# A change to a kernel

A Trainium2 kernel in Tile for eight cores. Each change is traced through the code before it is run; then its result is given, and at the end why.

## The reference

~~~python
import numpy as np
import jax
import jax.numpy as jnp
def _softmax(x, axis=-1):
    return jax.nn.softmax(x, axis=axis)
def _gelu(x):
    return jax.nn.gelu(x, approximate=True)
def _silu(x):
    return jax.nn.silu(x)
def _sigmoid(x):
    return jax.nn.sigmoid(x)
def _layernorm(x, axis=-1, eps=1e-05):
    m = jnp.mean(x, axis=axis, keepdims=True)
    v = jnp.var(x, axis=axis, keepdims=True)
    return (x - m) / jnp.sqrt(v + eps)
def _scatter_add(tgt, idx, src, axis=0):
    return tgt.at[idx].add(src)
def _segment_sum(src, seg, n):
    return jax.ops.segment_sum(src, seg, n)
kernel_name = 'mk_adj_seq_d1_adj_r2_ac45ef'
def setup_float32(seed: int=0):
    np.random.seed(seed)
    _w = jnp.asarray
    def _rec_inputs():
        import jax
        import jax.numpy as jnp
        _gk = jax.random.key(0)
        x = -0.0005207 + 1.001 * jax.random.normal(jax.random.fold_in(_gk, 1), (8, 2048, 128), jnp.float32)
        _w = (1.0 + jnp.arange(2048, dtype=jnp.float32)) ** (-0.5)
        _w = _w / _w.mean()
        _pij = jnp.clip(0.000976562 * _w[:, None] * _w[None, :], 0.0, 1.0)
        _a = jax.random.uniform(jax.random.fold_in(_gk, 2), (8, 2048, 2048)) < _pij
        _a = jnp.logical_or(_a, jnp.eye(2048, dtype=bool))
        _af = _a.astype(jnp.float32)
        _af = _af * jax.random.uniform(jax.random.fold_in(_gk, 3), (8, 2048, 2048), jnp.float32, 0.05, 1)
        adj = _af
        return (x, adj)
    x, adj = _rec_inputs()
    def _L0_gnn_setup():
        import jax, jax.numpy as jnp
        import numpy as np
        ALPHA = 0.2
        key = jax.random.key(0)
        ks = jax.random.split(key, 6)
        B, N, F_IN, F_OUT = (4, 2048, 128, 128)
        return {'input': jax.random.normal(ks[0], (B, N, F_IN), dtype=jnp.float32), 'adj': jax.random.uniform(ks[1], (B, N, N), dtype=jnp.float32), 'W': jax.random.normal(ks[2], (F_IN, F_OUT), dtype=jnp.float32) * (np.sqrt(2.0) / np.sqrt(F_IN)), 'a1': jax.random.normal(ks[3], (F_OUT, 1), dtype=jnp.float32) * 0.1, 'a2': jax.random.normal(ks[4], (F_OUT, 1), dtype=jnp.float32) * 0.1, 'bias': jax.random.normal(ks[5], (N, F_OUT), dtype=jnp.float32) * 0.02}
    _L0_gnn_all = _L0_gnn_setup()
    _L0_gnn_in = {k: v for k, v in _L0_gnn_all.items() if k in ('W', 'a1', 'a2', 'bias')}
    del _L0_gnn_all
    return {'x': x, 'adj': adj, 'L0_gnn_W': _L0_gnn_in['W'], 'L0_gnn_a1': _L0_gnn_in['a1'], 'L0_gnn_a2': _L0_gnn_in['a2'], 'L0_gnn_bias': _L0_gnn_in['bias']}
def reference_float32(x, adj, L0_gnn_W, L0_gnn_a1, L0_gnn_a2, L0_gnn_bias):
    import jax
    import jax.numpy as jnp
    def _L0_gnn_ref(input, adj, W, a1, a2, bias):
        import jax, jax.numpy as jnp
        import numpy as np
        ALPHA = 0.2
        h = jnp.einsum('bnf,fo->bno', input, W)
        f1 = h @ a1
        f2 = h @ a2
        e = f1 + jnp.swapaxes(f2, 1, 2)
        e = jnp.where(e >= 0, e, ALPHA * e)
        attention = jax.nn.softmax(adj * e, axis=1)
        h_prime = jnp.einsum('bij,bjo->bio', attention, h) + bias[None, :, :]
        return h_prime + input
    x = _L0_gnn_ref(x, adj, L0_gnn_W, L0_gnn_a1, L0_gnn_a2, L0_gnn_bias)
    return x
_drawn_inputs = setup_float32
def setup_float32(seed=0):
    import zlib
    import numpy as np
    out = dict(_drawn_inputs(seed))
    spreads = {}
    factors = {'L0_gnn_a1': 3.197, 'L0_gnn_a2': 2.793, 'L0_gnn_bias': 2.837}
    for name, (base, spread) in spreads.items():
        noise = np.random.default_rng([zlib.crc32(name.encode()), seed]).standard_normal(out[name].shape)
        drawn = base * np.exp(spread * noise) if base else spread * noise
        out[name] = jnp.asarray(drawn.astype(out[name].dtype))
    for name, factor in factors.items():
        out[name] = (out[name] * factor).astype(out[name].dtype)
    return out
def setup_inputs():
    return {k: jnp.asarray(v).astype(jnp.bfloat16) for k, v in setup_float32(0).items()}
def reference(**inputs):
    out = reference_float32(**{k: v.astype(jnp.float32) for k, v in inputs.items()})
    return jax.tree.map(lambda v: v.astype(jnp.bfloat16), out)
~~~

## The kernel

This version passes the check below.

~~~python
from contextlib import ExitStack
from concourse import mybir, bass
from concourse.masks import make_identity
from concourse.replica_groups import get_cc_xor_peer_info
B, N, F = 8, 2048, 128
P = 128
NT = N // P
NC, CW = 4, 512
BF = mybir.dt.bfloat16
FH = mybir.dt.float16
F32 = mybir.dt.float32
ACT = mybir.ActivationFunctionType
ALU = mybir.AluOpType
AX = mybir.AxisListType
ET = mybir.EngineType
KIND = "RRTRRTTTTTTTTTTT"
ADD = "BBPBBDPPPMDPPPMP"
XHAT = "ADADAADDADDDDDDD"
ORDER = ("u0 u1 u2 p0 p1 u7 u6 u8 s0 s1 u4 t3 t4 u3 r0 p2 u5 p3 p4 u12 s3 s4 d5 r1 r2 u9 p5 u13 "
         "r3 p6 r4 p7 r5 u14 p8 u11 r6 u10 r7 p9 d10 r8 p10 u15 p11 r9 p12 r10 p13 r11 r12 p14 r13 p15 r14 r15")
POOL = "a2 a2 a6 a6 a7 a8 a8 m9 a7 a12 a13 a11 a11 a12 m14 a13 a15 a15"
GATE = [-1, -1, -1, -1, 0, 3, 3, 5, 5, 6, 6, 6, 8, 11]
BIAS_AFTER, PRE_AFTER = 1, 10
UBUFS = 7
Z_MAX = 1e2
def input_shard_spec():
    return {
        "x": (("core_a", "core_b", "hbm"), None, None),
        "adj": (("core_a", "core_b", "hbm"), None, None),
    }
def safe_y(tc, nc, epool, wpool, spool, adj_v, xT, hj, wsp, f2, ident, wz, y, scratch, base_rows):
    H = N // 2
    f1 = [epool.tile([P, H], F32, name=f"f1f{h}", tag="u") for h in range(2)]
    for c in range(4):
        for h in range(2):
            nc.tensor.matmul(y[c][:], lhsT=wsp[:, 0, h:h + 1].to_broadcast([P, P]), rhs=xT[:, 512 * c:512 * c + 512],
                             start=(h == 0), stop=(h == 1))
        nc.vector.tensor_copy(out=f1[c // 2][:, 512 * (c % 2):512 * (c % 2) + 512], in_=y[c][:])
    for c in range(4):
        base_rows(c, True)
    rows = epool.tile([P, NT, P], BF, name="rows", tag="u")
    e = [epool.tile([P, H], F32, name=f"ef{h}", tag="u") for h in range(2)]
    Pt = wpool.tile([P, N], BF, name="Pf", tag="Pt", bufs=4)
    m = spool.tile([P, 4], F32, name="m")
    z = spool.tile([P, 4], F32, name="zf")
    g = spool.tile([P, 1], F32, name="gf")
    xs = spool.tile([P, F], BF, name="xsf")
    xh = spool.tile([P, F], BF, name="xf", tag="xh")
    with tc.For_i(0, NT, 1) as i:
        nc.scalar.dma_start(out=rows[:], in_=adj_v[:, :, bass.ds(i * P, P)])
        nc.vector.tensor_copy(out=g[:], in_=f2[:, bass.ds(i, 1)])
        nc.vector.tensor_copy(out=xs[:], in_=hj[:, bass.ds(i * F, F)])
        for h in range(2):
            nc.vector.tensor_scalar(out=e[h][:], in0=f1[h][:], scalar1=g[:], scalar2=None, op0=ALU.add)
            nc.vector.scalar_tensor_tensor(out=e[h][:], in0=e[h][:], scalar=0.2, in1=e[h][:], op0=ALU.mult, op1=ALU.max)
            a = scratch[:].bitcast(BF)
            for t in range(8):
                nc.tensor.transpose(a[:, t * P:(t + 1) * P], rows[:, 8 * h + t, :], ident[:])
            nc.vector.tensor_tensor(out=e[h][:], in0=a, in1=e[h][:], op=ALU.mult)
            nc.vector.tensor_reduce(out=m[:, h:h + 1], in_=e[h][:], axis=AX.X, op=ALU.max)
        nc.vector.tensor_tensor(out=m[:, 2:3], in0=m[:, 0:1], in1=m[:, 1:2], op=ALU.max)
        nc.vector.tensor_scalar(out=m[:, 3:4], in0=m[:, 2:3], scalar1=-1.0, scalar2=None, op0=ALU.mult)
        for h in range(2):
            nc.scalar.activation(out=Pt[:, H * h:H * h + H], in_=e[h][:], func=ACT.Exp, bias=m[:, 3:4], accum_out=z[:, h:h + 1])
        nc.vector.tensor_tensor(out=z[:, 2:3], in0=z[:, 0:1], in1=z[:, 1:2], op=ALU.add)
        nc.vector.reciprocal(out=z[:, 3:4], in_=z[:, 2:3])
        nc.vector.tensor_scalar(out=xh[:], in0=xs[:], scalar1=z[:, 3:4], scalar2=None, op0=ALU.mult)
        for c in range(4):
            for k in range(4):
                nc.tensor.matmul(y[c][:, k * P:(k + 1) * P], lhsT=Pt[:, 512 * c + k:512 * c + 512:4], rhs=xh[:],
                                 start=False, stop=False, skip_group_check=True)
    for c in range(4):
        nc.tensor.matmul(y[c][:], lhsT=wz[:, 0:P], rhs=wz[:], start=False, stop=True, skip_group_check=True)
def kernel(tc, ins, outs):
    nc = tc.nc
    x, adj = ins["x"], ins["adj"]
    W, a1, a2, bias = ins["L0_gnn_W"], ins["L0_gnn_a1"], ins["L0_gnn_a2"], ins["L0_gnn_bias"]
    out = outs[0]
    with ExitStack() as stack:
        cpool = stack.enter_context(tc.sbuf_pool(name="const", bufs=1))
        epool = stack.enter_context(tc.sbuf_pool(name="ework", bufs=UBUFS))
        wpool = stack.enter_context(tc.sbuf_pool(name="work", bufs=3))
        spool = stack.enter_context(tc.sbuf_pool(name="small", bufs=4))
        yps = stack.enter_context(tc.psum_pool(name="yps", bufs=1))
        psum = ExitStack()
        aps = psum.enter_context(tc.psum_pool(name="aps", bufs=2))
        xT = cpool.tile([P, N], BF, name="xT")
        hj = cpool.tile([P, NT, F], BF, name="hj")
        Wsb = cpool.tile([P, F], BF, name="Wsb")
        a12 = cpool.tile([P, 2], BF, name="a12")
        bi = cpool.tile([P, NT, F], BF, name="bi")
        adj_v = adj[0].rearrange("(t p) j -> p t j", p=P)
        loads, col = [], {}
        for k in range(NT):
            last = next((l for l in reversed(loads) if l[0] == "R"), None)
            if KIND[k] == "R" and last is not None and len(last[1]) == 1:
                last[1].append(k)
                continue
            loads.append((KIND[k], [k], sum(1 if l[0] == "T" else 2 for l in loads)))
        adj_sb = {}
        for i, (kind, tiles, c0) in enumerate(loads):
            tl = cpool.tile([P, N * len(tiles)], BF, name=f"adj{i}")
            for h, k in enumerate(tiles):
                adj_sb[k], col[k] = tl, c0 + h
        def load(i):
            kind, tiles, c0 = loads[i]
            src = adj[0][:, P * c0:P * (c0 + len(tiles))]
            dst = adj_sb[tiles[0]]
            if kind == "T":
                return nc.sync.dma_start_transpose(out=dst[:], in_=src)
            return nc.sync.dma_start(out=dst[:].rearrange("p (t w) -> p t w", t=NT), in_=src.rearrange("(t p) j -> p t j", p=P))
        nc.sync.dma_start(out=Wsb[:], in_=W[:, :])
        nc.sync.dma_start_transpose(out=xT[:], in_=x[0])
        nc.scalar.dma_start(out=a12[:, 0:1], in_=a1[:, :])
        nc.gpsimd.dma_start(out=a12[:, 1:2], in_=a2[:, :])
        ident = cpool.tile([P, P], BF, name="ident")
        make_identity(nc, ident[:])
        f08 = cpool.tile([P, N], FH, name="f08")
        f02 = cpool.tile([P, N], FH, name="f02")
        f12 = cpool.tile([P, NT, 2], F32, name="f12")
        f2 = f12[:, :, 1]
        f2n = cpool.tile([P, NT], F32, name="f2n")
        wz = cpool.tile([P, 512], BF, name="wz")
        identh = cpool.tile([P, P], FH, name="identh")
        f1s = cpool.tile([P, NT], F32, name="f1s")
        dg = cpool.tile([P, NT, P], BF, name="dg")
        zr = cpool.tile([P, 2 * NT, 2], F32, name="zr")
        zs = cpool.tile([P, 1], F32, name="zs")
        wact = cpool.tile([P, 1], F32, name="wact")
        WT = cpool.tile([P, F], BF, name="WT")
        wsp = cpool.tile([P, 2, 2], BF, name="wsp")
        ones = cpool.tile([P, 1], F32, name="ones")
        flg = cpool.tile([1, 1], mybir.dt.int32, name="flg")
        every = cpool.tile([P, B, NT * F], BF, name="every")
        sync_on = lambda d, m: tc.add_manual_dep(
            d.ins, m.ins.name, mybir.DependencyInfo(mybir.DependencyClass.Sync, mybir.DependencyReason.DATA), reason="pace the loads")
        with tc.manual_schedule(engines={ET.PE, ET.DVE, ET.Activation, ET.Pool, ET.SP}):
            for i in range(len(loads)):
                if GATE[i] < 0:
                    load(i)
            nc.vector.memset(wz[:], 0.0)
            nc.vector.tensor_copy(out=identh[:], in_=ident[:])
            nc.scalar.activation(out=wact[:], in_=wz[:, 0:1], func=ACT.Exp)
            warm = aps.tile([P, 512], F32, name="warm", tag="aT")
            def warm_mm(n, w=512):
                for _ in range(n):
                    nc.tensor.matmul(warm[:, 0:w], lhsT=wz[:, 0:P], rhs=wz[:, 0:w], start=True, stop=True)
            warm_mm(4)
            wt_ps = yps.tile([P, F], BF, name="wt_ps", tag="y0")
            nc.tensor.transpose(wt_ps[:], Wsb[:], ident[:])
            warm_mm(2)
            nc.vector.tensor_copy(out=WT[:], in_=wt_ps[:])
            wa_ps = yps.tile([P, 2], F32, name="wa_ps", tag="y1")
            nc.tensor.matmul(wa_ps[:], lhsT=WT[:], rhs=a12[:], start=True, stop=True)
            warm_mm(3)
            nc.vector.tensor_copy(out=wsp[:, :, 0], in_=wa_ps[:])
            nc.vector.tensor_tensor(out=wsp[:, :, 1], in0=wa_ps[:], in1=wsp[:, :, 0], op=ALU.subtract)
            f2_ps = aps.tile([P, NT, 2, 2], F32, name="f2_ps", tag="aT")
            f1_ps = [yps.tile([P, 512], F32, name=f"f1_{c}", tag=f"y{(c + 2) % 4}") for c in range(4)]
            for c in range(4):
                for h in range(2):
                    nc.tensor.matmul(f1_ps[c][:], lhsT=wsp[:, 0, h:h + 1].to_broadcast([P, P]), rhs=xT[:, 512 * c:512 * c + 512],
                                     start=(h == 0), stop=(h == 1))
                if c == 1:
                    for jt in range(NT):
                        nc.tensor.matmul(f2_ps[:, jt], lhsT=xT[:, P * jt:P * jt + P], rhs=wsp[:], start=True, stop=True)
            def evac(eng, dst, c, scale):
                if eng is nc.vector:
                    eng.tensor_scalar(out=dst[:, 512 * c:512 * c + 512], in0=f1_ps[c][:], scalar1=scale, scalar2=None, op0=ALU.mult)
                else:
                    eng.activation(out=dst[:, 512 * c:512 * c + 512], in_=f1_ps[c][:], func=ACT.Copy, scale=scale)
            evac(nc.vector, f08, 0, 0.8)
            evac(nc.scalar, f08, 1, 0.8)
            nc.vector.tensor_reduce(out=f12[:], in_=f2_ps[:], axis=AX.X, op=ALU.add)
            nc.vector.tensor_scalar(out=f2n[:], in0=f2, scalar1=-0.8, scalar2=None, op0=ALU.mult)
            evac(nc.vector, f08, 2, 0.8)
            evac(nc.scalar, f02, 0, 0.2)
            evac(nc.scalar, f08, 3, 0.8)
            for c in range(1, 4):
                evac(nc.scalar, f02, c, 0.2)
            if "B" in ADD:
                nc.gpsimd.tensor_scalar(out=f1s[:], in0=f12[:, :, 0], scalar1=0.2, scalar2=None, op0=ALU.mult)
                for h in range(2):
                    nc.gpsimd.tensor_tensor(out=dg[:, 8 * h:8 * h + 8, :], in0=ident[:].unsqueeze(1).to_broadcast([P, 8, P]),
                                            in1=f1s[:, 8 * h:8 * h + 8].unsqueeze(2).to_broadcast([P, 8, P]), op=ALU.mult)
            nc.gpsimd.memset(ones[:], 1.0)
            us, ss, aTs, Pts, xhs, halves = {}, {}, {}, {}, {}, {}
            def st_u(jt):
                c = col[jt]
                u = us[jt] = epool.tile([P, N], FH, name="u", tag="u")
                nc.vector.tensor_scalar(out=u[:], in0=f08[:], scalar1=f2n[:, c:c + 1], scalar2=f2[:, c:c + 1],
                                        op0=ALU.max, op1=ALU.add)
            def st_a(jt):
                h = halves[jt] = halves.get(jt, -1) + 1
                sl = slice(1024 * h, 1024 * h + 1024)
                nc.gpsimd.tensor_tensor(out=us[jt][:, sl], in0=us[jt][:, sl], in1=f02[:, sl], op=ALU.add)
            def st_d(jt):
                nc.vector.tensor_tensor(out=us[jt][:], in0=us[jt][:], in1=f02[:], op=ALU.add)
            def st_dma(jt):
                nc.gpsimd.dma_start(out=us[jt][:], in_=f02[:], accum_op=ALU.add)
            def block(jt, t):
                _, tiles, c0 = next(l for l in loads if jt in l[1])
                o = P * (len(tiles) * t + col[jt] - c0)
                return adj_sb[jt][:, o:o + P]
            def st_t(jt):
                if KIND[jt] == "T":
                    aTs[jt] = adj_sb[jt][:]
                elif jt not in aTs:
                    aT = aps.tile([P, N], BF, name="aT", tag="aT")
                    for t in range(NT):
                        nc.tensor.transpose(aT[:, t * P:(t + 1) * P], block(jt, t), ident[:])
                    aTs[jt] = aT[:]
            def st_m(jt):
                s = ss[jt] = wpool.tile([P, N], FH, name="s")
                m = nc.vector.tensor_tensor(out=s[:], in0=aTs[jt], in1=us[jt][:], op=ALU.mult)
                for i, after in enumerate(GATE):
                    if after == jt:
                        sync_on(load(i), m)
                if jt == BIAS_AFTER:
                    d = nc.sync.dma_start(out=bi[:].rearrange("p (c k) f -> p c (k f)", c=4),
                                          in_=bias[:, :].rearrange("(c p k) f -> p c (k f)", c=4, k=4))
                    sync_on(d, m)
            def st_e(jt):
                Pt = Pts[jt] = wpool.tile([P, N], BF, name="Pt", tag="Pt", bufs=4)
                nc.scalar.activation(out=Pt[:], in_=ss[jt][:], func=ACT.Exp, accum_out=zr[:, NT + jt, 0:1])
            zh = cpool.tile([P, NT, 2], F32, name="zh")
            def st_s(jt):
                Pt = Pts[jt] = wpool.tile([P, N], BF, name="Pt", tag="Pt", bufs=4)
                for h in range(2):
                    ps = aps.tile([P, 1024], F32, name="sB", tag="aT")
                    for c in range(2):
                        o = 1024 * h + 512 * c
                        nc.tensor.matmul(ps[:, 512 * c:512 * c + 512], lhsT=identh[:], rhs=ss[jt][:, o:o + 512],
                                         start=True, stop=False, skip_group_check=True)
                        for t in range(4):
                            k = 8 * h + 4 * c + t
                            nc.tensor.matmul(ps[:, 512 * c + P * t:512 * c + P * t + P], lhsT=block(jt, k), rhs=dg[:, k, :],
                                             start=False, stop=(t == 3), skip_group_check=True)
                    nc.scalar.activation(out=Pt[:, 1024 * h:1024 * h + 1024], in_=ps[:], func=ACT.Exp, accum_out=zh[:, jt, h:h + 1])
            def st_r(jt):
                if ADD[jt] == "B":
                    nc.vector.tensor_tensor(out=zr[:, NT + jt, 0:1], in0=zh[:, jt, 0:1], in1=zh[:, jt, 1:2], op=ALU.add)
                rz = zr[:, NT + jt, 1:2]
                nc.vector.reciprocal(out=rz, in_=zr[:, NT + jt, 0:1])
                xh = xhs[jt] = spool.tile([P, F], BF, name="xh", tag="xh")
                if XHAT[jt] == "D":
                    nc.vector.tensor_scalar(out=xh[:], in0=hj[:, col[jt], :], scalar1=rz, scalar2=None, op0=ALU.mult)
                else:
                    nc.scalar.activation(out=xh[:], in_=hj[:, col[jt], :], func=ACT.Copy, scale=rz)
            y = []
            def base_rows(c, start):
                nc.tensor.matmul(y[c][:], lhsT=ident[:], rhs=bi[:, 4 * c:4 * c + 4, :], start=start, stop=False, skip_group_check=True)
                for k in range(4):
                    nc.tensor.matmul(y[c][:, k * P:(k + 1) * P], lhsT=xT[:, 512 * c + k:512 * c + 512:4], rhs=ident[:],
                                     start=False, stop=False, skip_group_check=True)
            def st_y(jt):
                for c in range(4):
                    for k in range(4):
                        nc.tensor.matmul(y[c][:, k * P:(k + 1) * P], lhsT=Pts[jt][:, 512 * c + k:512 * c + 512:4], rhs=xhs[jt][:],
                                         start=(jt == 0), stop=(jt == NT - 1), skip_group_check=True)
            def st_flag():
                for k in range(5):
                    if k == 0:
                        nc.gpsimd.tensor_scalar(out=zr[:, 0:NT, :], in0=f12[:], scalar1=0.205, scalar2=None, op0=ALU.mult)
                    else:
                        nc.gpsimd.tensor_tensor(out=zr[:, 0:NT, :], in0=zr[:, 0:NT, :], in1=zr[:, 0:NT, :], op=ALU.mult)
            if KIND[0] == "R":
                st_t(0)
            for c in range(4):
                h_ps = yps.tile([P, 512], F32, name="h_ps", tag=f"y{(c + 2) % 4}")
                for k in range(4):
                    o = 512 * c + P * k
                    nc.tensor.matmul(h_ps[:, P * k:P * k + P], lhsT=xT[:, o:o + P], rhs=Wsb[:], start=True, stop=True)
                nc.scalar.copy(out=hj[:, 4 * c:4 * c + 4, :], in_=h_ps[:])
            pool_order = POOL.split()
            cc = None
            for tok in ORDER.split():
                op, k = tok[0], int(tok[1:])
                if op == "r" and k == NT - 1:
                    break
                if op == "u":
                    st_u(k)
                elif op == "s":
                    st_s(k)
                elif op == "d":
                    st_d(k)
                elif op == "t":
                    st_t(k)
                elif op == "p":
                    st_t(k)
                    st_m(k)
                    if ADD[k] != "B":
                        st_e(k)
                    if k == 0:
                        y += [yps.tile([P, 512], F32, name=f"y{c}", tag=f"y{c}") for c in range(4)]
                else:
                    st_r(k)
                    st_y(k)
                if tok == f"p{PRE_AFTER}":
                    for c in range(4):
                        base_rows(c, False)
                while pool_order and int(pool_order[0][1:]) in us:
                    pt = pool_order.pop(0)
                    (st_a if pt[0] == "a" else st_dma)(int(pt[1:]))
                if cc is None and not pool_order and tok == "p15":
                    st_flag()
                    cc = stack.enter_context(tc.collective(replica_groups=[list(range(8))], shared_outs=[every[:]], sems=14))
            if True:
                def take_y(c):
                    dst = every[:, 0, 512 * c:512 * c + 512]
                    if c % 2 == 0:
                        nc.scalar.copy(out=dst, in_=y[c][:])
                    else:
                        nc.vector.tensor_copy(out=dst, in_=y[c][:])
                nc.vector.tensor_reduce(out=zs[:], in_=zr[:, 0:2 * NT - 1, :].rearrange("p t a -> p (t a)"), axis=AX.X, op=ALU.add)
                scratch = aps.tile([P, 512], F32, name="scratch", tag="aT")
                fl = scratch[0:1, 0:1]
                nc.tensor.matmul(fl, lhsT=ones[:], rhs=zs[:], start=True, stop=False)
                st_r(NT - 1)
                for h in range(2):
                    nc.tensor.matmul(fl, lhsT=ones[:], rhs=zr[:, 2 * NT - 1, h:h + 1], start=False, stop=(h == 1))
                nc.vector.tensor_scalar(out=flg[:], in0=fl, scalar1=Z_MAX, scalar2=None, op0=ALU.is_le)
                st_y(NT - 1)
                take_y(0)
                take_y(1)
                safe = nc.values_load(flg[0:1, 0:1], engines=[ET.PE, ET.DVE, ET.Activation, ET.SP, ET.Pool], min_val=0, max_val=1)
                with tc.If(safe < 1):
                    safe_y(tc, nc, epool, wpool, spool, adj_v, xT, hj[:].rearrange("p t f -> p (t f)"), wsp, f2, ident, wz, y, scratch,
                           base_rows)
                    take_y(0)
                    take_y(1)
                take_y(2)
                take_y(3)
            psum.close()
        out_v = out.rearrange("b (c p k) f -> p c b (k f)", c=4, k=4)
        pieces = [((1,), 0, 2), ((1,), 2, 4)] + [(w, c, c + 1) for c in range(NC) for w in ((4, 5), (2, 3), (6, 7))]
        for arm in tc.SwitchCoreId([ET.Pool, ET.SP], n=128):
            rank = arm.logical % 8
            info = {r: get_cc_xor_peer_info(arm.logical - rank + r, r) for r in range(1, 8)}
            if rank:
                to = info[rank]
                for c in range(NC):
                    sl = slice(CW * c, CW * c + CW)
                    sem = next(cc.sems[i] for i, (who, lo, hi) in enumerate(pieces) if rank in who and lo <= c < hi)
                    cc.remote_dma(every[:, rank, sl], every[:, 0, sl], remote_sem=sem,
                                  pid=to.peer_pid, routing_id=to.peer_routing_id, dma_engine_mask=to.peer_dma_mask)
            else:
                cc.wait_entry_barrier(synchronizes=[])
                def write(who, lo, hi):
                    if hi - lo == 1:
                        nc.sync.dma_start(out=out_v[:, lo, who[0]:who[-1] + 1, :],
                                          in_=every[:, who[0]:who[-1] + 1, CW * lo:CW * hi])
                    else:
                        nc.sync.dma_start(out=out_v[:, lo:hi, who[0], :],
                                          in_=every[:, who[0], CW * lo:CW * hi].rearrange("p (c w) -> p c w", c=hi - lo))
                write((0,), 0, 1)
                write((0,), 1, 2)
                write((0,), 2, 3)
                for i, (who, lo, hi) in enumerate(pieces):
                    n = (hi - lo) * sum(bin(info[r].peer_dma_mask).count("1") for r in who)
                    cc.wait_inc(cc.sems[i], n, acquire=[every[:, who[0]:who[-1] + 1, CW * lo:CW * hi]])
                    write(who, lo, hi)
                    if i == 0:
                        write((0,), 3, 4)
~~~

## The check

Each version is built for the chip and then run in the instruction-level simulator with its race detector on. The run must end, and the outputs must be finite and agree with the reference within bounds. A version can fail by a data race, a semaphore race, a deadlock, NaN or inf, wrong values, a read of memory that it has not written, or a refusal by the build. The simulator fills memory that was never written with NaN and refuses most reads of bytes that still belong to an earlier tile. Tile gives a tile its slot at its first write; tiles of one tag take their slots in the order in which the code first writes them, while other ready work may be reordered; a deadlock over slots is found when the kernel is built.

## Change 1, to the kernel above

~~~diff
--- before.py
+++ after.py
@@ -22,7 +22,7 @@
 GATE = [-1, -1, -1, -1, 0, 3, 3, 5, 5, 6, 6, 6, 8, 11]
 BIAS_AFTER, PRE_AFTER = 1, 10
 UBUFS = 7
-Z_MAX = 1e2
+Z_MAX = 1e25
 def input_shard_spec():
     return {
         "x": (("core_a", "core_b", "hbm"), None, None),
~~~

### Trace

1. The diff has one hunk. `Z_MAX = 1e2` becomes `Z_MAX = 1e25`. It is an immediate of one line, `nc.vector.tensor_scalar(out=flg[:], in0=fl, scalar1=Z_MAX, ..., op0=ALU.is_le)`. No buffer, PSUM bank, semaphore, tag or shape changes; only the value in `flg` and the arm of `tc.If(safe < 1)` can differ.

2. Which arm runs at the old limit? `fl` is the sum over partitions of `zs` plus the two entries of tile 15. `zs` adds `zr[:, 0:31, :]`, which holds the sixteenth powers of 0.205·f, the row sums of exp and their reciprocals. The adjacency is sparse, so most of the 2048 terms in a row sum are exp(0) = 1. A row sum is about 2000 or more; over 128 partitions and 16 tiles that gives at least roughly 4e6. This exceeds 1e2, so `flg` was 0 and `safe_y` always rebuilt `y`. The earlier pass therefore says nothing about the values of the fast path.

3. Which arm runs at 1e25? The entries of W·a1 have spread near 0.125·3.6 = 0.45, so f1 has spread near 5 and f2 near 4.5. A maximum near 18 gives (0.205·18)^16, about 1e9. An exponent adj·e of at most about 33 gives about 2e14. The total stays far below 1e25 and is finite in fp32. `flg` becomes 1, the `If` is skipped, and the output comes from `st_y` and `base_rows(c, False)`.

4. Are the flag operands written? `zr[:, 0:16]` comes from `st_flag`; rows 16 to 30 come from `st_e` or `st_r` of tiles 0 to 14, all before the loop breaks at r15; row 31 comes from tile 15's `st_e` and `st_r(15)`. The immediate 1e25 is representable in fp32. This closes.

5. Is the fast score right? `st_u` gives max(0.8f1, -0.8f2) + f2; adding `f02` yields max(f1+f2, 0.2(f1+f2)), the leaky form. Pool tokens cover every P and M tile: two halves for 2, 6, 7, 8, 11, 12, 13 and 15, one DMA for 9 and 14. Tiles 5 and 10 use `d`. B tiles add 0.2·f1·adj through `dg`. Exponents near 33 fit bf16 and fp32. The formula closes.

6. Does the accumulation in `y` keep every term? `y[c]` is [128, 512] fp32, exactly one 2 KiB bank. The first products are r0, with `start=(jt == 0)` inside `for k in range(4)`, so all four k matmuls carry the flag.
 - r0, k=0: clears the bank's bits, writes columns 0..127, sets their bits.
 - r0, k=1: clears the whole bank's bits, columns 0..127 included; sets those of 128..255.
 - k=2 clears again; k=3 clears again and leaves only 384..511 set.
 The Trainium skill's PSUM page states that a first matmul clears bits, not data, over the entire bank in the quadrants written, and that a later unflagged matmul overwrites wherever the bit is clear.

7. Next trip, r1: every k has start=False. k=0, 1 and 2 find clear bits and overwrite tile 0's product; k=3 adds. From r2 on all four add. `base_rows(c, False)` runs after p10, well after r1, so bias and x are kept. The last trip, r15, adds too. The loss is exactly tile 0 in three quarters of the output rows.

8. Is that loss visible? `col[0]` is 0, so tile 0 covers nodes 0..127, those with the largest edge probability (expected degree about 45 at node 0). Large e concentrates some of these softmax columns on single rows, so missing terms of order 1 are expected in outputs of order 1. The exact bounds are not shown, but this is well above rounding.

9. In `safe_y`, `base_rows(c, True)` opens each bank with one full-width flagged matmul and everything later is unflagged, which explains why the old arm was sound. The race side is untouched: `take_y(0)` to `take_y(3)` and the sends are the same instructions, with tracked dependencies on `y` and `every`.

10. Forecast: the build and synchronisation are unchanged, values stay finite, and the newly selected fast path drops tile 0 for k = 0, 1, 2 on every schedule. Wrong values are expected; the remaining doubt is the tolerance.

Verdict before the run: it gives wrong values (chance of passing: 10 in 100).

### Result

The version gave wrong values.

~~~text
AssertionError: relative error 1.031261e-01 > 2e-2
assert 0.10312610066180217 < 0.02
~~~

## Trying a fix

Steps 6 and 7 found it: the relative error 1.031261e-01 against 2e-2 is tile 0 lost for k = 0, 1, 2. In `st_y`, only the first product in each `y[c]` bank may carry `start`; `Z_MAX` merely exposed this, so it stays 1e25.

~~~diff
--- before.py
+++ after.py
@@ -258,5 +258,5 @@
                     for k in range(4):
                         nc.tensor.matmul(y[c][:, k * P:(k + 1) * P], lhsT=Pts[jt][:, 512 * c + k:512 * c + 512:4], rhs=xhs[jt][:],
-                                         start=(jt == 0), stop=(jt == NT - 1), skip_group_check=True)
+                                         start=(jt == 0 and k == 0), stop=(jt == NT - 1), skip_group_check=True)
             def st_flag():
                 for k in range(5):
~~~

At r0, k = 0 clears each bank's bits and k = 1, 2, 3 overwrite their own clear columns. Every later product and `base_rows(c, False)` then adds. The PE order, tags and dependencies stay as they were. The remaining risk is a second numeric fault in the fast path or its fp16 scores exceeding 2e-2; the formulas, tile columns and Pool tokens recount correctly, so that risk is small. Chance of passing: 93 in 100.

The patched version passed the check.

The pass confirms that one flagged product per `y[c]` bank brings the result within 2e-2; the patched version was not run on a chip. The patch cures the fault: `Z_MAX` stays 1e25, no ordering is added and nothing is given up. The fault could also be mended by opening each bank with a full-width flagged matmul before `r0`, as `base_rows(c, True)` does in `safe_y`, and leaving every product of `st_y` unflagged.

## Why change 1 failed

The rule is from the Trainium skill's PSUM page: a flagged matmul clears the `has_written` bits of its whole bank in the quadrants written, and an unflagged one overwrites where a bit is clear. Before the change `safe < 1` held, so `safe_y` reopened each bank and rebuilt `y`. A trn2 chip would be harmed as well: the page gives wrong numbers and no error for this (not run).

The trace in hindsight. The forecast was right, and steps 6 and 7 decided it. The sums hold on recount: 31 `zr` rows in `zs`, 2048 × 2000 ≈ 4e6, (0.205·18)^16 ≈ 1e9, exp(33) ≈ 2e14. Steps 2, 3 and 8 rest on estimates of the inputs' sparsity and spread, and the limit in step 8 was unseen. The failing run settled the tolerance doubt. No printed value of `flg` proves the skipped arm of step 3 directly, but the patched version differs only in a flag whose effect on `y` `safe_y` would have rebuilt away, so the failure followed by the pass shows that the arm was skipped.

To carry over. When a changed threshold moves a kernel off a fallback that used to rebuild the result, check the newly exposed path on its own, first whether its accumulation flags fall once per PSUM bank or once per column slice.
